# A change to a kernel

A Trainium2 kernel in raw Bass. Each change is traced through the code before it is run; then its result is given, and at the end why.

## The inputs

From the reference program:

~~~python
kernel_name = 'mk_conv_preact_d2_conv_nchw64_r2_425499'
~~~

The reference program's inputs, by name, type and shape:

~~~text
x: float32 [16, 32, 128, 128]
L0_conv_att_w1: float32 [17, 32]
L0_conv_bn_gamma: float32 [17]
L0_conv_bn_beta: float32 [17]
L0_conv_att_w2: float32 [4, 17]
L0_conv_weight: float32 [4, 32, 1, 3, 3]
L0_conv_conv1_w: float32 [32, 32]
L0_conv_conv1_b: float32 [32]
L1_conv_w_hidden: float32 [192, 32]
L1_conv_w_dw: float32 [192, 1, 3, 3]
L1_conv_norm_w: float32 [64]
L1_conv_norm_b: float32 [64]
L1_conv_w_out: float32 [32, 64]
~~~

## The kernel

This version passes the check below. Parts that the changes do not touch are left out, as marked.

~~~python
from contextlib import ExitStack
from itertools import islice
import numpy as np
import concourse.bass as bass
from concourse import mybir
EPS = 1e-5
TEMPERATURE = 30.0
X_SCALE = 256.0
TINY = 1e-30
TABLES = {"tables": (("identity", 128), ("inverse", 192), ("w_out", 64), ("cross_sign", 1)),
          "weights": (("quarter_mean", 128), ("eye", 32), ("w1", 128), ("w2", 4), ("dyn_w", 36), ("conv1", 32),
                      ("conv1_b", 1), ("gamma", 1), ("beta", 1), ("hidden_qk", 32), ("dw_qk", 9), ("hidden_v", 32),
                      ("dw_v", 9), ("norm_w", 1), ("norm_b", 1))}
def constants():
    p = np.arange(128)
    same_channel = (p[:, None] % 32 == p[None, :] % 32).astype(np.float32)
    out = {"identity": np.eye(128, dtype=np.float32), "quarter_mean": same_channel / 4}
    out["eye"] = np.tile(np.eye(32, dtype=np.float32), (4, 1))
    u, v = np.divmod(np.arange(64), 8)
    mirror = 8 * (-u % 8) + -v % 8
    real = np.flatnonzero(mirror == np.arange(64))
    pairs = np.flatnonzero(mirror > np.arange(64))
# ... lines 23 to 28 left out
        dy, dx = tap // 3, tap % 3
# ... lines 30 to 32 left out
    row, tap = np.divmod(np.arange(72), 9)
# ... lines 34 to 38 left out
    out["inverse"] = np.tile(inverse, (4, 1)).astype(np.float32)
    out["cross_sign"] = np.tile(cross_sign, (4, 1)).astype(np.float32)
    return out
def build(nc, t, out):
    f32, f16 = mybir.dt.float32, mybir.dt.float16
    ALU, ACT, X_AXIS = mybir.AluOpType, mybir.ActivationFunctionType, mybir.AxisListType.X
    x = t["x"]
    NB, C, H, W = x.shape
    PIX = H * W
    Q = 4
    QPIX = PIX // Q
    NCH = QPIX // 512
    WP = W + 2
    HALF = H // 2 + 2
    BAND = H // Q + 2
    WIN = 100
    LAST = 2 * NB - 1
    SUMS = 6
    def dram(name, shape, dt):
        return nc.dram_tensor(name, shape, dt, kind="Internal").ap()
    x2_d = dram("x2_d", [NB, C, PIX], f32)
    xn_d = dram("xn_d", [NB, 2, C, H + 2, WP], f16)
    ctx = ExitStack()
    with ctx:
        def sb(name, cols, dt=f32, rows=128):
            return ctx.enter_context(nc.sbuf_tensor(name, [rows, cols], dt))[:, :]
        banks = [ctx.enter_context(nc.psum_tensor(f"bank{i}", [128, 512], f32))[:, :] for i in range(8)]
        def semaphore(name):
            return ctx.enter_context(nc.semaphore(name))
        def positive(value):
            return not isinstance(value, int) or value > 0
        s_small_in = semaphore("small_in")
        s_x_in = [semaphore(f"x_in{s}") for s in range(3)]
        s_x2_out = [semaphore(f"x2_out{s}") for s in range(3)]
        s_pads_stored = semaphore("pads_stored")
        s_xn_out = semaphore("xn_out")
        s_transforms_in = semaphore("transforms_in")
        s_xs_in = [semaphore(f"xs_in{s}") for s in range(3)]
        s_res_in = semaphore("res_in")
        s_out_stored = semaphore("out_stored")
        s_x_edges = semaphore("x_edges")
        s_pads_zero = semaphore("pads_zero")
        s_pool_consts = semaphore("pool_consts")
        s_win_room = semaphore("win_room")
        s_prep = semaphore("prep")
        s_prep_qk = semaphore("prep_qk")
        s_prep_v = semaphore("prep_v")
        s_qk_t = semaphore("qk_t")
        s_v_t = semaphore("v_t")
        s_hidden_hi = semaphore("hidden_hi")
        s_v_hi = semaphore("v_hi")
        s_low_qk = semaphore("low_qk")
        s_low_parts = semaphore("low_parts")
        s_taps_mm = semaphore("taps_mm")
        s_taps = semaphore("taps")
        s_g_mm = semaphore("g_mm")
        s_g_ready = semaphore("g_ready")
        s_st = {k: semaphore(f"st{k}") for k in (1, 2)}
        s_mv = semaphore("mv")
        s_mean_mm = semaphore("mean_mm")
        s_dev = semaphore("dev")
        s_dev_sq = semaphore("dev_sq")
        s_varq = semaphore("varq")
        s_var_mm = semaphore("var_mm")
        s_ve = semaphore("ve")
        s_rstd = semaphore("rstd")
        s_neg_mean = semaphore("neg_mean")
        s_centred = semaphore("centred")
        s_halo_zero = semaphore("halo_zero")
        s_shift1 = semaphore("shift1")
        s_quarter_xn = semaphore("quarter_xn")
        s_pooled_mm = semaphore("pooled_mm")
        s_pooled = semaphore("pooled")
        s_hid_mm = semaphore("hid_mm")
        s_hid = semaphore("hid")
        s_hid_relu = semaphore("hid_relu")
        s_logit_mm = semaphore("logit_mm")
        s_neg_max = semaphore("neg_max")
        s_neg_max_t = semaphore("neg_max_t")
        s_gate_exp = semaphore("gate_exp")
        s_gate_den = semaphore("gate_den")
        s_gate = semaphore("gate")
        s_chan_scale = semaphore("chan_scale")
        s_exps = semaphore("exps")
        s_exp_inv = semaphore("exp_inv")
        s_att = semaphore("att")
        s_att_mm = semaphore("att_mm")
        s_att_all = semaphore("att_all")
        s_agg = semaphore("agg")
        s_taps_w = semaphore("taps_w")
        s_conv_w = semaphore("conv_w")
        s_conv_mm = semaphore("conv_mm")
        s_x2_ready = semaphore("x2_ready")
        s_scale2 = semaphore("scale2")
        s_shift2 = semaphore("shift2")
        s_xh_ready = semaphore("xh_ready")
        s_x2n_ready = semaphore("x2n_ready")
        s_xl_ready = semaphore("xl_ready")
        s_win_ready = semaphore("win_ready")
        s_hidden_mm = semaphore("hidden_mm")
        s_h_ready = semaphore("h_ready")
        s_q_mm = semaphore("q_mm")
        s_q_copied = semaphore("q_copied")
        s_k_mm = semaphore("k_mm")
        s_prod_ready = semaphore("prod_ready")
        s_spectrum = semaphore("spectrum")
        s_inverse_mm = semaphore("inverse_mm")
        s_y_ready = semaphore("y_ready")
        s_pixel_stats = semaphore("pixel_stats")
        s_y_centred = semaphore("y_centred")
        s_var_eps = semaphore("var_eps")
        s_root = semaphore("root")
        s_y_norm = semaphore("y_norm")
        s_turned = semaphore("turned")
        s_t_copied = semaphore("t_copied")
        s_v_mm = semaphore("v_mm")
        s_gated = semaphore("gated")
        s_project_mm = semaphore("project_mm")
        s_res_done = semaphore("res_done")
        def at(ap, offset, *dims):
            return bass.AP(tensor=ap.tensor, offset=ap.offset + offset, ap=[ap.ap[0]] + [list(d) for d in dims])
# ... lines 160 to 167 left out
        WORDS = 53200
        arena = sb("arena", WORDS)
        top = [0]
        def take(cols, dt=f32):
            words = cols if dt == f32 else (cols + 1) // 2
            if words >= 16:
                top[0] = -(-top[0] // 16) * 16
            a = arena[:, top[0]:top[0] + words]
            top[0] += words
            assert top[0] <= WORDS, top[0]
            return a if dt == f32 else a.bitcast(dt)
# ... lines 179 to 187 left out
        hidden_w = take(128, f16)
        v_w = take(9 * 64, f16)
        powers = take(8)
        tiny = {n: take(c) for n, c in (("v_scale", 1), ("v_shift", 1), ("pixel_stats", 96), ("var_eps", 32), ("rstd", 32))}
        phases = top[0]
        xq = [take(BAND * W) for _ in range(3)]
        x2_1, x2_2 = [take(QPIX) for _ in range(2)]
# ... lines 195 to 206 left out
        st1, st2 = take(6 * NCH), take(6 * NCH)
        tiny |= {n: take(c) for n, c in (
            ("mv", 4), ("mean", 2), ("dev", 2), ("dev_sq", 2), ("varq", 2), ("ve", 2), ("rstds", 2), ("neg_mean", 1),
            ("x2_bias0", 1), ("x2_bias1", 1), ("shift1", 1), ("scale2", 1), ("shift2", 1),
            ("quarter_xn", 1), ("pooled", 1), ("hid", 1), ("hid_relu", 1), ("neg_max", 1), ("neg_max_t", 1), ("exps", 4),
            ("exp_sum", 1), ("exp_inv", 1), ("att", 4), ("att_all", 4), ("gate_exp", 1), ("gate_den", 1), ("gate", 1),
            ("chan_scale", 1), ("agg", 9), ("gammas", 1), ("qk_max", 1), ("qk_inv", 1), ("qk_back", 1),
# ... lines 214 to 220 left out
        Y = take(64 * 64)
        gated = [take(512) for _ in range(2)]
        res = take(2048)
        xs_late = take(HALF * WP, f16)
        top[0] = max(top[0], stage1_end)
        xs = [take(HALF * WP, f16) for _ in range(2)] + [xs_late]
        G_q = take(64 * 64)
        G_k = take(64 * 64)
        win = [take(1632, f16) for _ in range(3)]
        block = ctx.enter_context(nc.Block())
        def image(b):
            return b if 0 <= b < NB else None
        def psum_of(t, r):
            return banks[r] if t == 0 else banks[(4, 5, 6, 0)[r]]
        PIECES = ((0, 0), (0, 1), (0, 2), (0, 3), (1, 3), (1, 0), (1, 1), (1, 2))
        def columns(k):
            t, r = PIECES[k]
            return slice(1024 * r + 512 * t, 1024 * r + 512 * t + 512)
        @block.sync
        def _(sp):
# ... lines 241 to 252 left out
            def store_xn(b):
                for part, buf in ((0, xh), (1, xl)):
                    rows = xn_d[b, part, :, 1:H + 1, :].rearrange("ch (r c y) w -> ch r c (y w)", r=4, c=4)
                    for c in range(4):
                        sp.dma_start(rows[:, :, c, :], buf[32 * c:32 * c + 32, :].rearrange("p (r e) -> p r e", r=4)).then_inc(
                            s_xn_out, 16)
            def load_transforms():
                for buf, name in ((spectra, "spectra"), (row_mask, "row_mask"), (tap_rows, "tap_rows")):
                    rows, cols = t[name].shape
                    sp.dma_start(buf[0:rows, 0:cols], t[name]).then_inc(s_transforms_in, 16)
            def load_xs(u, paced=True):
                b, half = divmod(u, 2)
                for g in range(4):
                    src = xn_d[b, g % 2, :, half * (H // 2):half * (H // 2) + HALF, :].rearrange("c h w -> c (h w)")
                    sp.dma_start(xs[u % 3][32 * g:32 * g + 32, :], src).then_inc(s_xs_in[u % 3], 16)
                    if paced:
                        sp.wait_ge(s_xs_in[u % 3], 64 * (u // 3) + 16 * (g + 1))
            for name, pack in packs.items():
                sp.dma_start(pack, t[name]).then_inc(s_small_in, 16)
            sp.wait_ge(s_x_edges, 6)
            load_x(0, range(Q))
            load_transforms()
# ... lines 275 to 278 left out
            for b in range(-1, NB + 2):
# ... lines 280 to 284 left out
                if prev is not None:
                    sp.wait_ge(s_x2_ready, NCH * b)
                    store_x2(prev)
                if later is not None:
                    load_x(later, (2, 3))
                if b == NB + 1:
                    load_xs(1, paced=False)
                if older is not None:
                    sp.wait_ge(s_xl_ready, 4 * (older + 1))
                    store_xn(older)
                if b == NB - 3:
                    sp.wait_ge(s_xn_out, 128 * (older + 1))
                    sp.wait_ge(s_pads_stored, 32)
                    load_xs(0, paced=False)
            def image_rows(base, b, half, jr, s):
                first = (half * 8 + 2 * s + jr) * 8 * W
                return base[b, :, half * (PIX // 2):(half + 1) * (PIX // 2)].rearrange(
                    "c (l r) -> c l r", l=2)[:, :, first - half * (PIX // 2):first - half * (PIX // 2) + 8 * W]
            def load_res(u, pair):
                for s in range(2):
                    p0 = 64 * pair + 32 * s
                    sp.dma_start(res[p0:p0 + 32, :].rearrange("p (l r) -> p l r", l=2),
                                 image_rows(x2_d, u // 2, u % 2, pair, s)).then_inc(s_res_in, 16)
            def store_res(u):
                y = out.rearrange("b c h w -> b c (h w)")
                sp.wait_ge(s_res_done, 4 * (u + 1))
                for part in range(4):
                    pair, s = divmod(part, 2)
                    sp.dma_start(image_rows(y, u // 2, u % 2, pair, s),
                                 res[32 * part:32 * part + 32, :].rearrange("p (l r) -> p l r", l=2)).then_inc(s_out_stored, 16)
                    sp.wait_ge(s_out_stored, 64 * u + 16 * (part + 1))
            sp.wait_ge(s_xn_out, 128 * NB)
            load_res(0, 0)
            load_res(0, 1)
            for u in range(1, LAST + 1):
                if u < LAST:
                    sp.wait_ge(s_hidden_mm, 32 * u + 1)
                    load_xs(u + 1)
                store_res(u - 1)
                sp.wait_ge(s_inverse_mm, 4 * u + 3)
                load_res(u, 0)
                sp.wait_ge(s_res_in, 64 * u + 32)
                load_res(u, 1)
            store_res(LAST)
            sp.wait_ge(s_out_stored, 64 * 2 * NB)
        @block.gpsimd
        def _(pool):
            pool.memset(powers, -0.5).then_inc(s_pool_consts, 1)
            pool.memset(ones_row, 1.0).then_inc(s_pool_consts, 1)
            for s in range(3):
                pool.memset(xq[s][0:32, 0:W], 0.0).then_inc(s_x_edges, 1)
                pool.wait_ge(s_x_edges, 2 * s + 1)
                pool.memset(xq[s][96:128, (BAND - 1) * W:BAND * W], 0.0).then_inc(s_x_edges, 1)
                pool.wait_ge(s_x_edges, 2 * s + 2)
            pool.wait_ge(s_prep_v, 1)
            pool.memset(xh.bitcast(f32), 0.0).then_inc(s_pads_zero, 1)
            pool.memset(xl.bitcast(f32), 0.0).then_inc(s_pads_zero, 1)
            for s in range(3):
                pool.memset(win[s][:, 16 * WIN:1632].bitcast(f32), 0.0).then_inc(s_win_room, 1)
            pool.wait_ge(s_pool_consts, 2)
            pool.wait_ge(s_pads_zero, 2)
            pool.wait_ge(s_win_room, 3)
            for b in range(-1, NB + 1):
                pool.wait_ge(s_ve, b + 2)
                pool.tensor_tensor(tiny["rstds"], tiny["ve"], powers[:, 0:2], ALU.pow).then_inc(s_rstd, 1)
                pool.wait_ge(s_rstd, b + 2)
                if b + 1 < NB:
                    pool.wait_ge(s_centred, 4 * (b + 1) + 1)
                    pool.memset(xq[(b + 1) % 3][0:32, 0:W], 0.0).then_inc(s_halo_zero, 1)
                    pool.wait_ge(s_halo_zero, 2 * (b + 1) + 1)
# ... lines 355 to 361 left out
                    pool.tensor_tensor(tiny["rstd"][:, slot], tiny["var_eps"][:, slot], powers, ALU.pow).then_inc(s_root, 1)
# ... lines 363 to 366 left out
        def _(pe):
# ... lines 368 to 405 left out
            TAPS = ((0, 1), (0, 0), (0, 2), (1, 0), (1, 2), (2, 0), (2, 2), (1, 1), (2, 1))
# ... lines 407 to 463 left out
            def v_chunk(u, k, jr, groups, between):
# ... lines 465 to 469 left out
                for tap in range(9):
                    dy, dx = tap // 3, tap % 3
                    for s in range(2):
                        row = 8 * (2 * s + jr) + dy
                        mm = pe.matmul(v_banks[chunk % 3][64 * s:64 * s + 64, :], v_w[:, 64 * tap:64 * tap + 64],
                                       at(xs[u % 3], row * WP + 32 * k + dx, [32 * WP, 2], [WP, 8], [1, 32]),
                                       start=tap == 0, stop=tap == 8)
                    if (tap + 1) * groups // 9 > tap * groups // 9:
                        between()
                mm.then_inc(s_v_mm, 1)
            def turn(u, k, jr):
                pe.wait_ge(s_y_norm, 8 * u + 2 * k + jr + 1)
# ... lines 482 to 494 left out
            def front(u, tail):
                groups = iter(range(32 if u is not None else 0))
                def hidden(n=1):
                    for g in islice(groups, n):
                        hidden_group(u, g, banks[0:4] if tail is None else ring_banks)
                if tail is None:
                    hidden(8)
                    beside(NB, 5)
                    hidden(8)
                    beside(NB, 7)
                    hidden(16)
                    return
                hidden(3)
                for k in range(4):
                    v_chunk(tail, k, 1, (5, 5, 4, 3)[k], hidden)
                    if k > 0:
                        project(tail, k - 1)
                    turn(tail, k, 0)
                    if k < 3:
                        v_chunk(tail, k + 1, 0, (5, 4, 3)[k], hidden)
                    if k < 3 or u is None:
                        turn(tail, k, 1)
# ... lines 517 to 583 left out
        def _(act):
# ... lines 585 to 588 left out
            act.activation(v_w[:, 0:512], banks[7], ACT.Copy)
            act.activation(v_w[:, 512:576], banks[0][:, 0:64], ACT.Copy).then_inc(s_v_hi, 1)
            stats_psum = banks[7]
            def evacuate(b, k):
                if k == 0 and b > 2:
                    act.wait_ge(s_xl_ready, 4 * (b - 2))
                t, r = PIECES[k]
                act.wait_ge(s_conv_mm, NCH * b + (r + 1 if t == 0 else 8))
                act.activation(x2[b % 3][:, columns(k)], psum_of(t, r), ACT.Identity, bias=tiny[f"x2_bias{b % 2}"]).then_inc(s_x2_ready, 1)
            def centre_x(b, i):
                if b is not None:
                    act.wait_ge(s_neg_mean, b + 1)
                    piece = xq[b % 3][:, (0, 9, 17, 25)[i] * W:(9, 17, 25, 34)[i] * W]
                    act.activation(piece, piece, ACT.Identity, bias=tiny["neg_mean"]).then_inc(s_centred, 1)
            def norm(b, i):
                if b is not None:
                    act.wait_ge(s_shift2, b + 1)
                    act.wait_ge(s_x2_out[b % 3], 64 * (b // 3 + 1))
                    piece = x2[b % 3][:, QPIX // 2 * i:QPIX // 2 * (i + 1)]
                    act.activation(piece, piece, ACT.Identity, bias=tiny["shift2"], scale=tiny["scale2"]).then_inc(s_x2n_ready, 1)
            def high(b, i):
                if b is not None:
                    rows = slice(16 * i, 16 * i + 16)
                    act.wait_ge(s_x2n_ready, 2 * b + 1 + i)
                    if b == 0:
                        act.wait_ge(s_pads_stored, 32)
                    if b > 0:
                        act.wait_ge(s_xn_out, 128 * b)
                    act.activation(xh.rearrange("p (h w) -> p h w", w=WP)[:, rows, 1:W + 1],
                                   x2[b % 3].rearrange("p (h w) -> p h w", w=W)[:, rows, :], ACT.Copy).then_inc(s_xh_ready, 1)
# ... lines 619 to 655 left out
                if here is not None:
                    for k in range(4, NCH):
                        evacuate(here, k)
            high(NB - 2, 0)
            high(NB - 2, 1)
            h_rows = hwin.rearrange("p (c j) -> p c j", j=128)
            Y_out = Y.rearrange("p (s c j) -> p c s j", s=2, j=32)
            def windows_out(u, g, ring):
                pr, k = g // 4, g % 4
                first = 64 * (pr // 4) + 32 * (pr // 2 % 2) + 8 * k + 4 * (pr % 2)
                act.wait_ge(s_hidden_mm, 32 * u + g + 1)
                act.activation(h_rows[0:WIN, :, first:first + 4],
                               ring[g % len(ring)][0:WIN, :].rearrange("p (i c) -> p c i", i=4), ACT.Copy).then_inc(s_h_ready, 1)
            def turned_out(u, k, jr):
                act.wait_ge(s_turned, 8 * u + 2 * k + jr + 1)
                if k > 0:
                    act.wait_ge(s_project_mm, 4 * u + k)
                for lam in range(2):
                    ins = act.activation(at(gated[jr], 256 * lam, [32, 8], [8, 4], [1, 8]),
                                         at(banks[4], 64 * lam, [8, 8], [128, 4], [1, 8]), ACT.Identity,
                                         bias=tiny["v_shift"], scale=tiny["v_scale"])
                ins.then_inc(s_t_copied, 1)
            def front(u, tail):
                groups = iter(range(32 if u is not None else 0))
                def some(n):
                    for g in islice(groups, n):
                        windows_out(u, g, banks[0:4] if tail is None else ring_banks)
                if tail is None:
                    some(16)
                    norm(NB - 1, 0)
                    norm(NB - 1, 1)
                    some(8)
                    high(NB - 1, 0)
                    some(8)
                    high(NB - 1, 1)
                    act.wait_ge(s_xl_ready, 4 * (NB - 1))
                    return
                for p, groups_before in enumerate((8, 5, 5, 4, 4, 3, 3)):
                    some(groups_before)
                    turned_out(tail, p // 2, p % 2)
                if u is None:
                    turned_out(tail, 3, 1)
            def spectral(u, tail):
                for m in range(8):
                    act.wait_ge(s_q_mm, 8 * u + m + 1)
                    if positive(16 * u + 2 * m - 2):
                        act.wait_ge(s_prod_ready, 16 * u + 2 * m - 2)
                    act.activation(q_sb[m % 2], q_bank, ACT.Copy).then_inc(s_q_copied, 1)
                    if m == 0 and tail is not None:
                        turned_out(tail, 3, 1)
                    if m in (3, 5):
                        inverse_out(u, m // 2 - 1)
                inverse_out(u, 2)
                inverse_out(u, 3)
            def inverse_out(u, e):
                if u == 0 and e == 0:
                    act.wait_ge(s_xl_ready, 4 * NB)
                act.wait_ge(s_inverse_mm, 4 * u + e + 1)
                for c in range(4):
                    act.activation(Y_out[:, 16 * e + c:16 * e + 16:4, :, :],
                                   i_banks(e)[c][:, 256 * (e % 2):256 * (e % 2) + 256].rearrange("p (c s j) -> p c s j", s=2, j=32),
                                   ACT.Copy).then_inc(s_y_ready, 1)
            front(0, None)
            spectral(0, None)
            act.wait_ge(s_xn_out, 128 * NB)
            for b in range(NB - 1):
                for half in (1, 0):
                    u = 2 * b + 2 - half
# ... lines 724 to 729 left out
        def _(dve):
            T = tiny
# ... lines 732 to 770 left out
            dve.tensor_scalar(T["v_scale"], small["norm_w"], T["v_back"], None, ALU.mult)
            dve.tensor_scalar(T["v_shift"], small["norm_b"], T["v_back"], None, ALU.mult)
# ... lines 773 to 782 left out
            def first_stats(b, pieces):
                if b is not None:
                    dve.wait_ge(s_x_in[b % 3], 64 * (b // 3 + 1))
                    for k in pieces:
                        dve.bn_stats(st1[:, 6 * k:6 * k + 6], xq[b % 3][:, W + 512 * k:W + 512 * k + 512]).then_inc(s_st[1], 1)
            def second_stats(b, pieces):
                if b is not None:
                    for k in pieces:
                        dve.wait_ge(s_x2_ready, NCH * b + k + 1)
                        dve.bn_stats(st2[:, 6 * k:6 * k + 6], x2[b % 3][:, columns(k)]).then_inc(s_st[2], 1)
            def low(b, i):
                if b is not None:
                    dve.wait_ge(s_xh_ready, 2 * b + 1 + i // 2)
                    rows = slice(8 * i, 8 * i + 8)
                    padded = lambda a: a.rearrange("p (h w) -> p h w", w=WP)[:, rows, 1:W + 1]
                    dve.tensor_tensor(padded(xl), x2[b % 3].rearrange("p (h w) -> p h w", w=W)[:, rows, :], padded(xh),
                                      ALU.subtract).then_inc(s_xl_ready, 1)
            def aggregate(turn, prev, after):
                if prev is not None:
# ... lines 802 to 813 left out
                dve.tensor_copy(T["mean"], stats_bank[:, 0:2])
# ... lines 815 to 819 left out
            def variance_eps(turn):
                dve.wait_ge(s_var_mm, turn)
                dve.tensor_scalar(T["ve"], stats_bank[:, 2:4], EPS, None, ALU.add).then_inc(s_ve, 1)
            def shifts(turn, prev, after):
                dve.wait_ge(s_rstd, turn)
                if prev is not None:
                    dve.tensor_scalar(T["scale2"], T["rstds"][:, 0:1], X_SCALE, None, ALU.mult).then_inc(s_scale2, 1)
                    dve.wait_ge(s_scale2, prev + 1)
                    dve.scalar_tensor_tensor(T["shift2"], T["mean"][:, 0:1], -1.0, T["scale2"], ALU.mult, ALU.mult).then_inc(s_shift2, 1)
                if after is not None:
                    dve.scalar_tensor_tensor(T["shift1"], T["mean"][:, 1:2], -1.0, T["rstds"][:, 1:2], ALU.mult, ALU.mult).then_inc(s_shift1, 1)
                    dve.wait_ge(s_shift1, after + 1)
                    dve.scalar_tensor_tensor(T["quarter_xn"], T["mv"][:, 2:3], T["rstds"][:, 1:2], T["shift1"], ALU.mult,
                                             ALU.add).then_inc(s_quarter_xn, 1)
# ... lines 834 to 909 left out
                first_stats(later, range(1, 3))
                weights(after)
                first_stats(later, range(3, NCH))
            for i in range(4):
                low(NB - 2, i)
            Y4 = Y.rearrange("p (s c j) -> p s c j", s=2, j=32)
            over = lambda a: a.rearrange("p (s j) -> p s j", s=2).unsqueeze(2).broadcast_to([128, 2, 64, 4])
            def window(u, r):
                if positive(32 * u + 4 * (r - 2)):
                    dve.wait_ge(s_hidden_mm, 32 * u + 4 * (r - 2))
                if r == 0:
                    dve.wait_ge(s_xs_in[u % 3], 64 * (u // 3 + 1))
                dve.tensor_copy(win[(8 * u + r) % 3][:, 0:16 * WIN].rearrange("p (j y x) -> p j y x", y=10, x=10),
                                     at(xs[u % 3], 8 * r * WP, [8, 16], [WP, 10], [1, 10])).then_inc(s_win_ready, 1)
            def pixel_stats(u, p):
                if p == 0:
                    dve.wait_ge(s_y_ready, 16 * (u + 1))
                for s in range(2):
                    for j in range(0, 4, 2):
                        first = 24 * (p % 4) + 12 * s + 3 * j
                        ins = dve.bn_stats(T["pixel_stats"][:, first:first + 6], at(Y, 2048 * s + 4 * p + j, [32, 64], [1, 2]))
                ins.then_inc(s_pixel_stats, 1)
            def variance(u, p):
                dve.wait_ge(s_pixel_stats, 8 * u + p + 1)
                slot = slice(8 * (p % 4), 8 * (p % 4) + 8)
                dve.tensor_scalar(T["var_eps"][:, slot], at(T["pixel_stats"], 24 * (p % 4) + 2, [3, 8]), 1.0 / 64, EPS, ALU.mult,
                                  ALU.add).then_inc(s_var_eps, 1)
# ... lines 937 to 946 left out
                dve.tensor_tensor(piece, piece, over(T["rstd"][:, slot]), ALU.mult).then_inc(s_y_norm, 1)
            def gate(u, k, jr):
                dve.wait_ge(s_t_copied, 8 * u + 2 * k + jr + 1)
                dve.wait_ge(s_v_mm, 8 * u + 2 * k + jr + 1)
                dve.tensor_tensor(gated[jr], gated[jr], v_banks[(2 * k + jr) % 3], ALU.mult).then_inc(s_gated, 1)
            def residual(u, k):
                dve.wait_ge(s_project_mm, 4 * u + k + 1)
                if k == 0:
                    dve.wait_ge(s_res_in, 64 * (u + 1))
                piece = at(res, 32 * k, [1024, 2], [W, 8], [1, 32])
                dve.tensor_tensor(piece, banks[6].rearrange("p (l r w) -> p l r w", l=2, r=8), piece, ALU.add).then_inc(s_res_done, 1)
            def front(u, tail):
                rows = iter(range(3, 8) if u is not None else ())
                def windows(n=1):
                    for r in islice(rows, n):
                        window(u, r)
                if tail is None:
                    second_stats(NB - 1, range(4, NCH))
                    aggregate(NB + 2, NB - 1, None)
                    windows(1)
                    quarter_variance(NB + 2, None)
                    variance_eps(NB + 2)
                    shifts(NB + 2, NB - 1, None)
                    windows(4)
                    for i in range(4):
                        low(NB - 1, i)
                    return
                pixel_stats(tail, 0)
                variance(tail, 0)
                centre(tail, 0)
                pixel_stats(tail, 1)
                variance(tail, 1)
                scale(tail, 0)
                windows()
                centre(tail, 1)
                pixel_stats(tail, 2)
                variance(tail, 2)
                scale(tail, 1)
                windows()
                for p in range(8):
                    if p < 7 or u is None:
                        gate(tail, p // 2, p % 2)
                    if p < 5:
                        pixel_stats(tail, p + 3)
                        variance(tail, p + 3)
                    if p > 0:
                        windows()
                    if p < 6:
                        centre(tail, p + 2)
                        scale(tail, p + 2)
                    if p in (2, 4, 6):
                        residual(tail, p // 2 - 1)
            def spectrum(u, m):
                first = 1024 * (m % 4)
                dve.wait_ge(s_prod_ready, 16 * u + 2 * m + 2)
                dve.scalar_tensor_tensor(at(prod, first, [512, 2], [1, 128]), at(prod, first + 384, [512, 2], [1, 128]),
# ... lines 1003 to 1005 left out
            def spectral(u, tail):
                for n in range(16):
                    m, quad = n // 2, n % 2
                    if quad == 0:
                        dve.wait_ge(s_q_copied, 8 * u + m + 1)
                        dve.wait_ge(s_k_mm, 8 * u + m + 1)
                        if positive(4 * u + m // 2 - 1):
                            dve.wait_ge(s_inverse_mm, 4 * u + m // 2 - 1)
                    first = 1024 * (m % 4) + 512 * quad
                    dve.tensor_tensor(prod[:, first:first + 512].rearrange("p (a b x) -> p a b x", a=2, b=2),
                                      at(k_banks[m % 2], 256 * quad, [128, 2], [0, 2], [1, 128]),
                                      at(q_sb[m % 2], 256 * quad, [0, 2], [128, 2], [1, 128]), ALU.mult).then_inc(s_prod_ready, 1)
                    if quad == 1 and m < 6:
                        spectrum(u, m)
                    if n == 1 and tail is not None:
                        gate(tail, 3, 1)
                    if n == 5 and tail is not None:
                        residual(tail, 3)
                if u < LAST:
                    for r in range(3):
                        window(u + 1, r)
            dve.wait_ge(s_win_room, 3)
            for r in range(3):
                window(0, r)
            front(0, None)
# ... lines 1031 to 1036 left out
def kernel(**inputs):
# ... lines 1038 to 1040 left out
    def padded(v, rows):
        return np.pad(v, ((0, rows - v.shape[0]), (0, 0)))
    def column(v):
        return v.reshape(-1, 1)
# ... lines 1045 to 1048 left out
    arrays = {
# ... lines 1050 to 1052 left out
        "dyn_w": np.tile(dyn.transpose(1, 0, 2, 3).reshape(32, 36), (4, 1)),
        "conv1": np.tile(a["L0_conv_conv1_w"].T, (4, 1)),
        "conv1_b": np.tile(column(a["L0_conv_conv1_b"]), (4, 1)),
# ... lines 1056 to 1058 left out
        "hidden_v": np.tile(hidden[128:], (2, 1)), "dw_v": np.tile(dw[128:], (2, 1)),
        "norm_w": np.tile(column(a["L1_conv_norm_w"]), (2, 1)), "norm_b": np.tile(column(a["L1_conv_norm_b"]), (2, 1)),
# ... lines 1061 to 1067 left out
    t = {n: nc.dram_tensor(f"{n}_in", v.shape, mybir.dt.from_np(v.dtype), kind="ExternalInput").ap() for n, v in arrays.items()}
    out = nc.dram_tensor("out", a["x"].shape, mybir.dt.float32, kind="ExternalOutput").ap()
# ... lines 1070 to 1073 left out
~~~

## The check

Each version is built for the chip and then run in the instruction-level simulator with its race detector on. The run must end, and the outputs must be finite and agree with the reference within bounds. A version can fail by a data race, a semaphore race, a deadlock, NaN or inf, wrong values, a read of memory that it has not written, or a refusal by the build. The simulator fills memory that was never written with NaN and refuses most reads of bytes that still belong to an earlier tile.

## Change 1, to the kernel above

~~~diff
--- before.py
+++ after.py
@@ -54,6 +54,9 @@
     WIN = 100
     LAST = 2 * NB - 1
     SUMS = 6
+    EARLY = 2
+    TOP = 42
+    HALVES = 2 * (NB - EARLY)
     def dram(name, shape, dt):
         return nc.dram_tensor(name, shape, dt, kind="Internal").ap()
     x2_d = dram("x2_d", [NB, C, PIX], f32)
@@ -73,13 +76,14 @@
         s_pads_stored = semaphore("pads_stored")
         s_xn_out = semaphore("xn_out")
         s_transforms_in = semaphore("transforms_in")
-        s_xs_in = [semaphore(f"xs_in{s}") for s in range(3)]
+        s_xs_in = [semaphore(f"xs_in{s}") for s in range(2)]
         s_res_in = semaphore("res_in")
+        s_half_in = semaphore("half_in")
         s_out_stored = semaphore("out_stored")
         s_x_edges = semaphore("x_edges")
         s_pads_zero = semaphore("pads_zero")
         s_pool_consts = semaphore("pool_consts")
-        s_win_room = semaphore("win_room")
+        s_half_pads = semaphore("half_pads")
         s_prep = semaphore("prep")
         s_prep_qk = semaphore("prep_qk")
         s_prep_v = semaphore("prep_v")
@@ -134,6 +138,9 @@
         s_xh_ready = semaphore("xh_ready")
         s_x2n_ready = semaphore("x2n_ready")
         s_xl_ready = semaphore("xl_ready")
+        s_half_norm = semaphore("half_norm")
+        s_half_high = semaphore("half_high")
+        s_half_low = semaphore("half_low")
         s_win_ready = semaphore("win_ready")
         s_hidden_mm = semaphore("hidden_mm")
         s_h_ready = semaphore("h_ready")
@@ -188,7 +195,7 @@
         hidden_w = take(128, f16)
         v_w = take(9 * 64, f16)
         powers = take(8)
-        tiny = {n: take(c) for n, c in (("v_scale", 1), ("v_shift", 1), ("pixel_stats", 96), ("var_eps", 32), ("rstd", 32))}
+        tiny = {n: take(c) for n, c in (("v_scale", 1), ("v_shift", 1), ("pixel_stats", 96), ("var_eps", 32), ("rstd", 32), ("scale2", NB), ("shift2", NB))}
         phases = top[0]
         xq = [take(BAND * W) for _ in range(3)]
         x2_1, x2_2 = [take(QPIX) for _ in range(2)]
@@ -207,7 +214,7 @@
         st1, st2 = take(6 * NCH), take(6 * NCH)
         tiny |= {n: take(c) for n, c in (
             ("mv", 4), ("mean", 2), ("dev", 2), ("dev_sq", 2), ("varq", 2), ("ve", 2), ("rstds", 2), ("neg_mean", 1),
-            ("x2_bias0", 1), ("x2_bias1", 1), ("shift1", 1), ("scale2", 1), ("shift2", 1),
+            ("x2_bias0", 1), ("x2_bias1", 1), ("shift1", 1),
             ("quarter_xn", 1), ("pooled", 1), ("hid", 1), ("hid_relu", 1), ("neg_max", 1), ("neg_max_t", 1), ("exps", 4),
             ("exp_sum", 1), ("exp_inv", 1), ("att", 4), ("att_all", 4), ("gate_exp", 1), ("gate_den", 1), ("gate", 1),
             ("chan_scale", 1), ("agg", 9), ("gammas", 1), ("qk_max", 1), ("qk_inv", 1), ("qk_back", 1),
@@ -221,12 +228,13 @@
         Y = take(64 * 64)
         gated = [take(512) for _ in range(2)]
         res = take(2048)
-        xs_late = take(HALF * WP, f16)
+        half_x2 = take(2048)
         top[0] = max(top[0], stage1_end)
-        xs = [take(HALF * WP, f16) for _ in range(2)] + [xs_late]
+        xs = [take(HALF * WP, f16) for _ in range(2)]
+        half_high, half_low = [take(16 * WP, f16) for _ in range(2)]
         G_q = take(64 * 64)
         G_k = take(64 * 64)
-        win = [take(1632, f16) for _ in range(3)]
+        win = [take(16 * WIN, f16) for _ in range(3)]
         block = ctx.enter_context(nc.Block())
         def image(b):
             return b if 0 <= b < NB else None
@@ -260,13 +268,14 @@
                 for buf, name in ((spectra, "spectra"), (row_mask, "row_mask"), (tap_rows, "tap_rows")):
                     rows, cols = t[name].shape
                     sp.dma_start(buf[0:rows, 0:cols], t[name]).then_inc(s_transforms_in, 16)
-            def load_xs(u, paced=True):
-                b, half = divmod(u, 2)
+            def load_xs(u, first, last, wait_for):
+                b, h = divmod(u, 2)
+                done = 128 * (u // 2) + (64 if first else 0)
                 for g in range(4):
-                    src = xn_d[b, g % 2, :, half * (H // 2):half * (H // 2) + HALF, :].rearrange("c h w -> c (h w)")
-                    sp.dma_start(xs[u % 3][32 * g:32 * g + 32, :], src).then_inc(s_xs_in[u % 3], 16)
-                    if paced:
-                        sp.wait_ge(s_xs_in[u % 3], 64 * (u // 3) + 16 * (g + 1))
+                    src = xn_d[b, g % 2, :, h * (H // 2) + first:h * (H // 2) + last, :].rearrange("c h w -> c (h w)")
+                    sp.dma_start(xs[u % 2][32 * g:32 * g + 32, first * WP:last * WP], src).then_inc(s_xs_in[u % 2], 16)
+                    if positive(done + 16 * (g + 1 - wait_for)) and wait_for < 2 + g:
+                        sp.wait_ge(s_xs_in[u % 2], done + 16 * (g + 1 - wait_for))
             for name, pack in packs.items():
                 sp.dma_start(pack, t[name]).then_inc(s_small_in, 16)
             sp.wait_ge(s_x_edges, 6)
@@ -287,24 +296,26 @@
                     store_x2(prev)
                 if later is not None:
                     load_x(later, (2, 3))
-                if b == NB + 1:
-                    load_xs(1, paced=False)
-                if older is not None:
+                if older is not None and older < EARLY:
                     sp.wait_ge(s_xl_ready, 4 * (older + 1))
                     store_xn(older)
-                if b == NB - 3:
-                    sp.wait_ge(s_xn_out, 128 * (older + 1))
+                if b in (NB - 3, NB + 1):
+                    u = (b - NB + 3) // 4
+                    sp.wait_ge(s_xn_out, 128)
                     sp.wait_ge(s_pads_stored, 32)
-                    load_xs(0, paced=False)
+                    load_xs(u, 0, TOP, 4)
+                    load_xs(u, TOP, HALF, 4)
             def image_rows(base, b, half, jr, s):
                 first = (half * 8 + 2 * s + jr) * 8 * W
                 return base[b, :, half * (PIX // 2):(half + 1) * (PIX // 2)].rearrange(
                     "c (l r) -> c l r", l=2)[:, :, first - half * (PIX // 2):first - half * (PIX // 2) + 8 * W]
-            def load_res(u, pair):
-                for s in range(2):
-                    p0 = 64 * pair + 32 * s
-                    sp.dma_start(res[p0:p0 + 32, :].rearrange("p (l r) -> p l r", l=2),
+            def load_res(u):
+                for part in range(4):
+                    pair, s = divmod(part, 2)
+                    sp.dma_start(res[32 * part:32 * part + 32, :].rearrange("p (l r) -> p l r", l=2),
                                  image_rows(x2_d, u // 2, u % 2, pair, s)).then_inc(s_res_in, 16)
+                    if part > 0:
+                        sp.wait_ge(s_res_in, 64 * u + 16 * part)
             def store_res(u):
                 y = out.rearrange("b c h w -> b c (h w)")
                 sp.wait_ge(s_res_done, 4 * (u + 1))
@@ -313,18 +324,48 @@
                     sp.dma_start(image_rows(y, u // 2, u % 2, pair, s),
                                  res[32 * part:32 * part + 32, :].rearrange("p (l r) -> p l r", l=2)).then_inc(s_out_stored, 16)
                     sp.wait_ge(s_out_stored, 64 * u + 16 * (part + 1))
-            sp.wait_ge(s_xn_out, 128 * NB)
-            load_res(0, 0)
-            load_res(0, 1)
+            def load_half(u):
+                b, h = divmod(u + 2 * EARLY, 2)
+                if u > 0:
+                    sp.wait_ge(s_half_low, 2 * u)
+                for g in range(4):
+                    first = (64 * h + 16 * g) * W
+                    sp.dma_start(half_x2[32 * g:32 * g + 32, :], x2_d[b, :, first:first + 16 * W]).then_inc(s_half_in, 16)
+                    if g > 0:
+                        sp.wait_ge(s_half_in, 64 * u + 16 * g)
+            def store_half(u):
+                b, h = divmod(u + 2 * EARLY, 2)
+                done = 128 * EARLY + 128 * u
+                if u == 0:
+                    sp.wait_ge(s_half_pads, 2)
+                sp.wait_ge(s_half_low, 2 * (u + 1))
+                for part, buf in ((0, half_high), (1, half_low)):
+                    for g in range(4):
+                        first = 1 + 64 * h + 16 * g
+                        sp.dma_start(xn_d[b, part, :, first:first + 16, :].rearrange("c h w -> c (h w)"),
+                                     buf[32 * g:32 * g + 32, :]).then_inc(s_xn_out, 16)
+                        if 4 * part + g > 1:
+                            sp.wait_ge(s_xn_out, done + 16 * (4 * part + g - 1))
+            for s in range(3):
+                sp.wait_ge(s_x2_out[s], 64 * len(range(s, NB, 3)))
+            sp.wait_ge(s_shift2, NB)
+            load_half(0)
             for u in range(1, LAST + 1):
+                sp.wait_ge(s_inverse_mm, 4 * u - 1)
+                if u > 1:
+                    load_xs(u, TOP, HALF, 2)
+                load_res(u - 1)
+                if u <= HALVES:
+                    store_half(u - 1)
+                if u < HALVES:
+                    load_half(u)
                 if u < LAST:
-                    sp.wait_ge(s_hidden_mm, 32 * u + 1)
-                    load_xs(u + 1)
+                    sp.wait_ge(s_v_mm, 8 * u)
+                    sp.wait_ge(s_xn_out, 128 * EARLY + 128 * min(u, HALVES))
+                    load_xs(u + 1, 0, TOP, 1)
                 store_res(u - 1)
-                sp.wait_ge(s_inverse_mm, 4 * u + 3)
-                load_res(u, 0)
-                sp.wait_ge(s_res_in, 64 * u + 32)
-                load_res(u, 1)
+            sp.wait_ge(s_inverse_mm, 4 * LAST + 4)
+            load_res(LAST)
             store_res(LAST)
             sp.wait_ge(s_out_stored, 64 * 2 * NB)
         @block.gpsimd
@@ -339,11 +380,11 @@
             pool.wait_ge(s_prep_v, 1)
             pool.memset(xh.bitcast(f32), 0.0).then_inc(s_pads_zero, 1)
             pool.memset(xl.bitcast(f32), 0.0).then_inc(s_pads_zero, 1)
-            for s in range(3):
-                pool.memset(win[s][:, 16 * WIN:1632].bitcast(f32), 0.0).then_inc(s_win_room, 1)
+            for buf in (half_high, half_low):
+                pool.memset(buf.bitcast(f32), 0.0).then_inc(s_half_pads, 1)
             pool.wait_ge(s_pool_consts, 2)
             pool.wait_ge(s_pads_zero, 2)
-            pool.wait_ge(s_win_room, 3)
+            pool.wait_ge(s_half_pads, 2)
             for b in range(-1, NB + 1):
                 pool.wait_ge(s_ve, b + 2)
                 pool.tensor_tensor(tiny["rstds"], tiny["ve"], powers[:, 0:2], ALU.pow).then_inc(s_rstd, 1)
@@ -472,7 +513,7 @@
                     for s in range(2):
                         row = 8 * (2 * s + jr) + dy
                         mm = pe.matmul(v_banks[chunk % 3][64 * s:64 * s + 64, :], v_w[:, 64 * tap:64 * tap + 64],
-                                       at(xs[u % 3], row * WP + 32 * k + dx, [32 * WP, 2], [WP, 8], [1, 32]),
+                                       at(xs[u % 2], row * WP + 32 * k + dx, [32 * WP, 2], [WP, 8], [1, 32]),
                                        start=tap == 0, stop=tap == 8)
                     if (tap + 1) * groups // 9 > tap * groups // 9:
                         between()
@@ -591,7 +632,10 @@
             stats_psum = banks[7]
             def evacuate(b, k):
                 if k == 0 and b > 2:
-                    act.wait_ge(s_xl_ready, 4 * (b - 2))
+                    act.wait_ge(s_x2_out[b % 3], 64 * (b // 3))
+                    act.wait_ge(s_st[2], NCH * (b - 2))
+                    if b - 3 < EARLY:
+                        act.wait_ge(s_xl_ready, 4 * (b - 2))
                 t, r = PIECES[k]
                 act.wait_ge(s_conv_mm, NCH * b + (r + 1 if t == 0 else 8))
                 act.activation(x2[b % 3][:, columns(k)], psum_of(t, r), ACT.Identity, bias=tiny[f"x2_bias{b % 2}"]).then_inc(s_x2_ready, 1)
@@ -601,13 +645,13 @@
                     piece = xq[b % 3][:, (0, 9, 17, 25)[i] * W:(9, 17, 25, 34)[i] * W]
                     act.activation(piece, piece, ACT.Identity, bias=tiny["neg_mean"]).then_inc(s_centred, 1)
             def norm(b, i):
-                if b is not None:
+                if b is not None and b < EARLY:
                     act.wait_ge(s_shift2, b + 1)
                     act.wait_ge(s_x2_out[b % 3], 64 * (b // 3 + 1))
                     piece = x2[b % 3][:, QPIX // 2 * i:QPIX // 2 * (i + 1)]
-                    act.activation(piece, piece, ACT.Identity, bias=tiny["shift2"], scale=tiny["scale2"]).then_inc(s_x2n_ready, 1)
+                    act.activation(piece, piece, ACT.Identity, bias=tiny["shift2"][:, b:b + 1], scale=tiny["scale2"][:, b:b + 1]).then_inc(s_x2n_ready, 1)
             def high(b, i):
-                if b is not None:
+                if b is not None and b < EARLY:
                     rows = slice(16 * i, 16 * i + 16)
                     act.wait_ge(s_x2n_ready, 2 * b + 1 + i)
                     if b == 0:
@@ -656,8 +700,6 @@
                 if here is not None:
                     for k in range(4, NCH):
                         evacuate(here, k)
-            high(NB - 2, 0)
-            high(NB - 2, 1)
             h_rows = hwin.rearrange("p (c j) -> p c j", j=128)
             Y_out = Y.rearrange("p (s c j) -> p c s j", s=2, j=32)
             def windows_out(u, g, ring):
@@ -681,20 +723,29 @@
                     for g in islice(groups, n):
                         windows_out(u, g, banks[0:4] if tail is None else ring_banks)
                 if tail is None:
-                    some(16)
-                    norm(NB - 1, 0)
-                    norm(NB - 1, 1)
-                    some(8)
-                    high(NB - 1, 0)
-                    some(8)
-                    high(NB - 1, 1)
-                    act.wait_ge(s_xl_ready, 4 * (NB - 1))
+                    for s in (1, 2):
+                        act.wait_ge(s_x2_out[s], 64 * len(range(s, NB, 3)))
+                    act.wait_ge(s_st[2], NCH * (NB - 1))
+                    some(32)
                     return
                 for p, groups_before in enumerate((8, 5, 5, 4, 4, 3, 3)):
                     some(groups_before)
                     turned_out(tail, p // 2, p % 2)
                 if u is None:
                     turned_out(tail, 3, 1)
+            def norm_half(u, i):
+                if u < HALVES:
+                    b, piece = u // 2 + EARLY, half_x2[:, 1024 * i:1024 * i + 1024]
+                    act.wait_ge(s_shift2, b + 1)
+                    act.wait_ge(s_half_in, 64 * (u + 1))
+                    act.activation(piece, piece, ACT.Identity, bias=tiny["shift2"][:, b:b + 1], scale=tiny["scale2"][:, b:b + 1]).then_inc(
+                        s_half_norm, 1)
+            def high_half(u, i):
+                if u < HALVES:
+                    act.wait_ge(s_half_norm, 2 * u + i + 1)
+                    act.wait_ge(s_xn_out, 128 * EARLY + 128 * u)
+                    act.activation(half_high.rearrange("p (h w) -> p h w", w=WP)[:, 8 * i:8 * i + 8, 1:W + 1],
+                                   half_x2[:, 1024 * i:1024 * i + 1024].rearrange("p (h w) -> p h w", w=W), ACT.Copy).then_inc(s_half_high, 1)
             def spectral(u, tail):
                 for m in range(8):
                     act.wait_ge(s_q_mm, 8 * u + m + 1)
@@ -703,13 +754,18 @@
                     act.activation(q_sb[m % 2], q_bank, ACT.Copy).then_inc(s_q_copied, 1)
                     if m == 0 and tail is not None:
                         turned_out(tail, 3, 1)
+                    if m in (1, 4):
+                        norm_half(u, m // 4)
+                    if m in (2, 6):
+                        high_half(u, m // 4)
                     if m in (3, 5):
                         inverse_out(u, m // 2 - 1)
                 inverse_out(u, 2)
                 inverse_out(u, 3)
             def inverse_out(u, e):
                 if u == 0 and e == 0:
-                    act.wait_ge(s_xl_ready, 4 * NB)
+                    act.wait_ge(s_x2_out[0], 64 * len(range(0, NB, 3)))
+                    act.wait_ge(s_st[2], NCH * NB)
                 act.wait_ge(s_inverse_mm, 4 * u + e + 1)
                 for c in range(4):
                     act.activation(Y_out[:, 16 * e + c:16 * e + 16:4, :, :],
@@ -717,7 +773,7 @@
                                    ACT.Copy).then_inc(s_y_ready, 1)
             front(0, None)
             spectral(0, None)
-            act.wait_ge(s_xn_out, 128 * NB)
+            act.wait_ge(s_xn_out, 128 * EARLY)
             for b in range(NB - 1):
                 for half in (1, 0):
                     u = 2 * b + 2 - half
@@ -791,7 +847,7 @@
                         dve.wait_ge(s_x2_ready, NCH * b + k + 1)
                         dve.bn_stats(st2[:, 6 * k:6 * k + 6], x2[b % 3][:, columns(k)]).then_inc(s_st[2], 1)
             def low(b, i):
-                if b is not None:
+                if b is not None and b < EARLY:
                     dve.wait_ge(s_xh_ready, 2 * b + 1 + i // 2)
                     rows = slice(8 * i, 8 * i + 8)
                     padded = lambda a: a.rearrange("p (h w) -> p h w", w=WP)[:, rows, 1:W + 1]
@@ -823,9 +879,9 @@
             def shifts(turn, prev, after):
                 dve.wait_ge(s_rstd, turn)
                 if prev is not None:
-                    dve.tensor_scalar(T["scale2"], T["rstds"][:, 0:1], X_SCALE, None, ALU.mult).then_inc(s_scale2, 1)
+                    dve.tensor_scalar(T["scale2"][:, prev:prev + 1], T["rstds"][:, 0:1], X_SCALE, None, ALU.mult).then_inc(s_scale2, 1)
                     dve.wait_ge(s_scale2, prev + 1)
-                    dve.scalar_tensor_tensor(T["shift2"], T["mean"][:, 0:1], -1.0, T["scale2"], ALU.mult, ALU.mult).then_inc(s_shift2, 1)
+                    dve.scalar_tensor_tensor(T["shift2"][:, prev:prev + 1], T["mean"][:, 0:1], -1.0, T["scale2"][:, prev:prev + 1], ALU.mult, ALU.mult).then_inc(s_shift2, 1)
                 if after is not None:
                     dve.scalar_tensor_tensor(T["shift1"], T["mean"][:, 1:2], -1.0, T["rstds"][:, 1:2], ALU.mult, ALU.mult).then_inc(s_shift1, 1)
                     dve.wait_ge(s_shift1, after + 1)
@@ -910,17 +966,15 @@
                 first_stats(later, range(1, 3))
                 weights(after)
                 first_stats(later, range(3, NCH))
-            for i in range(4):
-                low(NB - 2, i)
             Y4 = Y.rearrange("p (s c j) -> p s c j", s=2, j=32)
             over = lambda a: a.rearrange("p (s j) -> p s j", s=2).unsqueeze(2).broadcast_to([128, 2, 64, 4])
             def window(u, r):
                 if positive(32 * u + 4 * (r - 2)):
                     dve.wait_ge(s_hidden_mm, 32 * u + 4 * (r - 2))
-                if r == 0:
-                    dve.wait_ge(s_xs_in[u % 3], 64 * (u // 3 + 1))
+                if r in (0, TOP // 8):
+                    dve.wait_ge(s_xs_in[u % 2], 128 * (u // 2) + (64 if r == 0 else 128))
                 dve.tensor_copy(win[(8 * u + r) % 3][:, 0:16 * WIN].rearrange("p (j y x) -> p j y x", y=10, x=10),
-                                     at(xs[u % 3], 8 * r * WP, [8, 16], [WP, 10], [1, 10])).then_inc(s_win_ready, 1)
+                                     at(xs[u % 2], 8 * r * WP, [8, 16], [WP, 10], [1, 10])).then_inc(s_win_ready, 1)
             def pixel_stats(u, p):
                 if p == 0:
                     dve.wait_ge(s_y_ready, 16 * (u + 1))
@@ -968,8 +1022,6 @@
                     variance_eps(NB + 2)
                     shifts(NB + 2, NB - 1, None)
                     windows(4)
-                    for i in range(4):
-                        low(NB - 1, i)
                     return
                 pixel_stats(tail, 0)
                 variance(tail, 0)
@@ -996,6 +1048,12 @@
                         scale(tail, p + 2)
                     if p in (2, 4, 6):
                         residual(tail, p // 2 - 1)
+            def low_half(u, i):
+                if u < HALVES:
+                    dve.wait_ge(s_half_high, 2 * u + i + 1)
+                    padded = lambda a: a.rearrange("p (h w) -> p h w", w=WP)[:, 8 * i:8 * i + 8, 1:W + 1]
+                    dve.tensor_tensor(padded(half_low), half_x2[:, 1024 * i:1024 * i + 1024].rearrange("p (h w) -> p h w", w=W),
+                                      padded(half_high), ALU.subtract).then_inc(s_half_low, 1)
             def spectrum(u, m):
                 first = 1024 * (m % 4)
                 dve.wait_ge(s_prod_ready, 16 * u + 2 * m + 2)
@@ -1021,10 +1079,12 @@
                         gate(tail, 3, 1)
                     if n == 5 and tail is not None:
                         residual(tail, 3)
+                    if n == 9:
+                        low_half(u, 0)
                 if u < LAST:
                     for r in range(3):
                         window(u + 1, r)
-            dve.wait_ge(s_win_room, 3)
+                low_half(u, 1)
             for r in range(3):
                 window(0, r)
             front(0, None)
~~~

### Trace

1. Hunks in order.
   - Constants `EARLY`, `TOP`, `HALVES`.
   - `s_xs_in` goes from 3 to 2; `s_half_in`, `s_half_pads`, `s_half_norm`, `s_half_high`, `s_half_low` are new; `s_win_room` goes.
   - `scale2`/`shift2` become `NB` columns wide and move before `phases`.
   - `xs_late` becomes `half_x2`; `half_high`, `half_low` are added; `win` shrinks from 1632 to 1600 columns.
   - SP: `load_xs` in two row ranges with `wait_for`; `load_res` merged; `load_half`, `store_half` and a new main loop.
   - Pool: memsets of the half buffers replace those of the window tails.
   - PE: `xs[u % 2]`.
   - ACT: `evacuate`, `norm`, `high` guarded; `norm_half`, `high_half`.
   - DVE: `low`, `shifts`, `window`, `low_half`.

2. Shapes. `NCH` conv pieces use 8 `PIECES`, so QPIX = 4096; eight rows are one 1024-column piece, so W = H = 128, WP = 130, HALF = 66. `half_x2` needs 16*128 = 2048 columns and has them; `half_high` has 16*130 = 2080 f16, 1040 words for the memset. `half_x2` takes 2048 words where `xs_late` took 4290. Both are written before any read.

3. Do the scale columns survive? `shifts` writes `[:, prev:prev + 1]`, and `norm_half` waits `s_shift2 >= b + 1` and reads column b. The names are gone from the later `tiny |=`, so the allocation before `phases` is not overlaid. This holds.

4. Half images, u = 0: `divmod(0 + 4, 2)` gives image 2, h = 0. Partition group g gets rows 16g to 16g+15; `store_half` writes padded rows 1+16g onward, side pads zero from the Pool memset. For u = 1 the first row is 65. `load_half(0)` follows `s_x2_out` for all images, so `x2_d` is complete. `load_half(u)` waits `s_half_low 2*u`, after both `low_half` reads. `high_half` waits `s_xn_out 256 + 128*u` before overwriting. Last half, `HALVES - 1`: image NB-1, h = 1. Consistent.

5. Does early data reach tile 0 and 1? At `b == NB - 3`, `s_xn_out >= 128` asks for image 0. Image 1's stores wait `s_xl_ready 8`, downstream of `high(1)`, which waits 128, so they cannot supply that count. At NB+1, u = (4)//4 = 1, the same image. Closed.

6. Reuse of `xs`. `load_xs(2, 0, TOP, 1)` writes `xs[0]` after `s_v_mm >= 8`, the end of tile 0's eight chunks; its windows fed hidden products finished earlier. The rest, rows 42 to 65, loads in trip u = 2 after `s_inverse_mm >= 7`. `window(2, 5)` reads rows 40 to 49 and waits 128 + 128. Rows below 42 serve r = 0..4 (last row 4*8+9 = 41). Exact. Tile 4 is loaded at u = 3 with `s_xn_out >= 256 + 384`, covering both halves of image 2. No row is missing.

7. Deadlock? At u = 1, SP waits `s_inverse_mm 3`, then `s_half_low 2`. `low_half(0, 1)` follows `window(1, 0..2)`, whose tile was loaded at NB+1. `window(2, 0)` comes after front(1, 0), which feeds `s_v_mm 8`. `s_res_in 64` comes from `load_res(0)`, before the `store_half` wait. At LAST, `s_inverse_mm 4*LAST + 4` ends spectral work, and the final residuals follow `load_res(LAST)`. No cycle in the printed lines.

8. `evacuate` lost the transitive guard of `low` for later images; now it waits `s_x2_out[b % 3] >= 64*(b//3)` and `s_st[2] >= 8*(b - 2)`. For b = 5 these are image 2's store and its statistics. `front(0, None)` waits x2 slots 1, 2 and statistics to NB-1; `inverse_out` waits slot 0 and all. Those readers are covered, although the layout of lines 195 to 220 is unseen.

9. The `win` tail: 16*100 = 1600 columns are written by `window`, and the old 32 zero columns are gone. Does PE read past 1600? `hidden_group` is left out. A 128-column stationary slice at 1500 would reach 1628; a 100-column slice ends at 1600. ACT reads only rows `0:WIN`. It stays an open risk, not a finding.

10. The waits on counted DMAs. In the kernel before, `load_xs` paced exactly, `16 * (g + 1)` after each transfer, or left four unpaced with readers asking for the full 64. Now `load_xs(0, 0, TOP, 4)`: at g = 3, `done` = 0 and 16*(4-4) = 0, so there is no wait. `load_xs(0, TOP, HALF, 4)` follows immediately: its one wait, 64 at g = 3, comes after all four are issued. Eight transfers of 16 on `s_xs_in[0]` can be in flight.

11. What does `window(0, 0)` require? `s_xs_in[0] >= 64`, then it reads rows 0 to 9 on all four partition groups. Is 64 necessarily the first four transfers? The Trainium skill's DMA page says completion is not FIFO per issuing engine and that two DMAs in flight on one semaphore can fill each other's count. Two small bottom-row transfers (24 rows against 42) could supply 32 of the 64. Nothing printed orders the bottom loads after the top loads' completion. Tile 1 at NB+1 does the same on `s_xs_in[1]`.

12. Other trips repeat it for pacing: `load_half` waits `64*u + 16*g` with g + 1 issued; `load_res` waits `16*part` with part + 1 issued; `store_half` at index 2 waits `done + 16` with three issued. `load_xs(2, 0, TOP, 1)` ended on `done + 48`, and at u = 2 `load_xs(2, TOP, HALF, 2)` follows, although `store_res(0)` and later waits intervene. Each lagging wait of `load_half`, `load_res` and `store_half` can be met by more than one set of increments. Final consumers such as `s_half_in 64*(u+1)` do ask for full counts, so for those only the pacing waits are ambiguous.

13. Weighing. Buffers, rows and the dependency cycle hold. The first ambiguous waits are those on `s_xs_in[0]`, with `window(0, 0)` depending on them for data. If the detector orders completions of one queue, the version could pass; the cited rule gives no such order. The unseen `win` read is a lesser risk. The forecast is a semaphore race.

Verdict before the run: it fails with a semaphore race (chance of passing: 40 in 100).

### Result

The version failed with a semaphore race.

~~~text
SemaphoreRace: SP (I-232) waits for semaphore $110 xs_in0 >= 64, which can be met by SP (I-223) (incremented it to 16), SP (I-224) (incremented it to 32), SP (I-225) (incremented it to 48), SP (I-226) (incremented it to 64) and also by SP (I-227) (incremented it to 80), SP (I-228) (incremented it to 96), SP (I-229) (incremented it to 112), SP (I-230) (incremented it to 128): on hardware the wait may pass after either.
~~~

## Trying a fix

Steps 10 to 12 find it: I-223 to I-226 are the top loads, I-227 to I-230 the bottom loads, and the wait for 64 follows both. Each wait must count everything issued; the lagging waits of `load_res`, `load_half` and `store_half` need the same.

~~~diff
--- before.py
+++ after.py
@@ -275,6 +275,6 @@
                     src = xn_d[b, g % 2, :, h * (H // 2) + first:h * (H // 2) + last, :].rearrange("c h w -> c (h w)")
                     sp.dma_start(xs[u % 2][32 * g:32 * g + 32, first * WP:last * WP], src).then_inc(s_xs_in[u % 2], 16)
-                    if positive(done + 16 * (g + 1 - wait_for)) and wait_for < 2 + g:
-                        sp.wait_ge(s_xs_in[u % 2], done + 16 * (g + 1 - wait_for))
+                    if g + 1 >= wait_for:
+                        sp.wait_ge(s_xs_in[u % 2], done + 16 * (g + 1))
             for name, pack in packs.items():
                 sp.dma_start(pack, t[name]).then_inc(s_small_in, 16)
@@ -315,6 +315,5 @@
                     sp.dma_start(res[32 * part:32 * part + 32, :].rearrange("p (l r) -> p l r", l=2),
                                  image_rows(x2_d, u // 2, u % 2, pair, s)).then_inc(s_res_in, 16)
-                    if part > 0:
-                        sp.wait_ge(s_res_in, 64 * u + 16 * part)
+                    sp.wait_ge(s_res_in, 64 * u + 16 * (part + 1))
             def store_res(u):
                 y = out.rearrange("b c h w -> b c (h w)")
@@ -332,6 +331,5 @@
                     first = (64 * h + 16 * g) * W
                     sp.dma_start(half_x2[32 * g:32 * g + 32, :], x2_d[b, :, first:first + 16 * W]).then_inc(s_half_in, 16)
-                    if g > 0:
-                        sp.wait_ge(s_half_in, 64 * u + 16 * g)
+                    sp.wait_ge(s_half_in, 64 * u + 16 * (g + 1))
             def store_half(u):
                 b, h = divmod(u + 2 * EARLY, 2)
@@ -345,6 +343,5 @@
                         sp.dma_start(xn_d[b, part, :, first:first + 16, :].rearrange("c h w -> c (h w)"),
                                      buf[32 * g:32 * g + 32, :]).then_inc(s_xn_out, 16)
-                        if 4 * part + g > 1:
-                            sp.wait_ge(s_xn_out, done + 16 * (4 * part + g - 1))
+                        sp.wait_ge(s_xn_out, done + 16 * (4 * part + g + 1))
             for s in range(3):
                 sp.wait_ge(s_x2_out[s], 64 * len(range(s, NB, 3)))
~~~

Every patched wait asks for exactly the total issued so far, so no uncounted increment is in flight. Bottom rows are issued only after the top rows' 64, which also makes the wait in `window(u, 0)` safe. The added waits depend only on transfers already issued and close no cycle. What remains is the unseen read of the `win` tail and the overlay of `half_x2`, either of which the first fault may have hidden. Chance of passing: 77 in 100.

The patched version passed the check.

The run confirms that the patched version passes; it was not run on a chip. The patch cures the fault but gives up overlap: bottom loads now follow the top loads' completion, and `load_res`, `load_half`, `store_half` and `load_xs(u + 1, 0, TOP, 1)` run one transfer at a time, where exact waits after pairs would also do. "Each wait must count everything issued" is too broad: `window(u, 0)` may leave out bottom increments, ordered after SP's wait for the top. No hunk was tested alone.

## Why change 1 failed

The Trainium skill's DMA page decides the case: completion is not FIFO per issuing engine, so DMAs in flight on one semaphore can fill each other's count. An uncounted increment is safe only when it is ordered after the wait or after the counted increments. Before the change only four transfers counted towards each 64. On a chip the rule permits stale rows in `window(0, 0)`; whether they occur at that late point was not tried.

The trace in hindsight. The forecast was right. Step 10 decided it by finding the wait of 64 after eight issued transfers, and step 11 added the rule.

The result settles step 13's doubt for this wait: the detector does not order the increments of these eight transfers, although all are on one queue. By the same rule step 12's lagging waits are further faults of the same kind; the message does not name them, and no run shown tests them alone. The patched version makes those waits exact too.

Step 9 rested on the left-out `hidden_group`; the patched version keeps that `win` size, so the check accepts it.

To carry over. When several DMAs increment one semaphore, check at each wait whether an increment that it does not count is ordered after the wait or after all the increments that it counts. If it is ordered after neither, it can meet the wait in place of a counted one. Then issue the later DMAs after an exact wait for the earlier ones, wait for the total of both, or give each group its own semaphore.
